# A change to a kernel

A Trainium2 kernel in raw Bass. Each change is traced through the code before it is run; then its result is given, and at the end why.

## The inputs

From the reference program:

~~~python
kernel_name = 'mk_xattn_ffn_d1_seqx_r4_6cc75c'
~~~

The reference program's inputs, by name, type and shape:

~~~text
x: float32 [4, 512, 512]
ctx_2048: float32 [4, 1601, 512]
L0_xattn_q_w: float32 [512, 512]
L0_xattn_q_b: float32 [512]
L0_xattn_k_w: float32 [512, 512]
L0_xattn_k_b: float32 [512]
L0_xattn_v_w: float32 [512, 512]
L0_xattn_v_b: float32 [512]
L0_xattn_k_img_w: float32 [512, 512]
L0_xattn_k_img_b: float32 [512]
L0_xattn_v_img_w: float32 [512, 512]
L0_xattn_v_img_b: float32 [512]
L0_xattn_o_w: float32 [512, 512]
L0_xattn_o_b: float32 [512]
L0_xattn_norm_q_w: float32 [512]
L0_xattn_norm_k_w: float32 [512]
L0_xattn_norm_k_img_w: float32 [512]
L0_ffn_router_w: float32 [32, 512]
L0_ffn_e_bias: float32 [32]
L0_ffn_W_gate: float32 [32, 512, 256]
L0_ffn_W_up: float32 [32, 512, 256]
L0_ffn_W_down: float32 [32, 256, 512]
L0_ffn_shared_gate: float32 [512, 512]
L0_ffn_shared_up: float32 [512, 512]
L0_ffn_shared_down: float32 [512, 512]
~~~

## The kernel

This version passes the check below. Parts that the changes do not touch are left out, as marked.

~~~python
from contextlib import ExitStack
import numpy as np
import concourse.bass as bass
from concourse import mybir
ALU = mybir.AluOpType
ACT = mybir.ActivationFunctionType
F32 = mybir.dt.float32
F16 = mybir.dt.float16
U32 = mybir.dt.uint32
P = 128
BASE = 16512
B, L, D = 4, 512, 512
T = B * L
NC = D // P
HEADS, HD = 16, 32
NG = HEADS // 4
TXT, IMG = 1344, 257
KT = 13
# ... lines 19 to 22 left out
QT = L // P
WS = 256.0
# ... lines 25 to 35 left out
STEPS = NG * KT
# ... lines 37 to 42 stand in the diff
TURN_SLOT = [10, 12, 14, 15]
E, TOPK, CAP, I = 32, 4, 80, 256
GRP, TOPG = 8, 3
NT = T // P
I2 = 512
NI = I2 // P
TROW = D + E
DUMMY = P
BIG = 1000.0
RING = 8
GATHERS = 4
RSCALE = 2.5
WQ, WK, WV, WKI, WVI, WO = range(6)
OB, KB, KW, QB, QW = 0, 1, 3, 5, 6
SG, SU, SD = range(3)
class Memory:
    def __init__(self, nc):
# ... lines 60 to 69 left out
        self.sel = at("sel", 172 * KB_, [P, NG, 2, P], F32)
        self.mxrow = at("mxrow", 176 * KB_, [P, NG, L], F16)
        self.vec = at("vec", 180 * KB_, [P, 7, D], F32)
        self.raw = at("raw", 194 * KB_, [P, 2, D], F32)
        self.hl0 = at("hl0", 198 * KB_, [P, 2, D], F16)
        self.rcp = at("rcp", 200 * KB_, [P, L], F32)
        self.ident = at("ident", 202 * KB_, [P, P], F16)
        self.ones = at("ones", 202 * KB_ + 256, [P, 3, NG, HD], F32)
# ... lines 78 to 80 left out
        self.chk = at("chk", 205 * KB_ + 512, [P, 2, B], F32)
# ... lines 82 to 89 left out
        self.x2t = [at(f"x2t{i}", o * KB_, [P, QT, 2, NC, P], F16) for i, o in enumerate((48, 56, 64, 76))]
        self.x1_last = at("x1_last", 8 * KB_, [P, QT, D], F32)
# ... lines 92 to 97 left out
        self.gt = [at(f"gt{i}", 44 * KB_ + 512 * i, [P, NT, GRP], F32) for i in range(6)]
        self.ex = at("ex", 16 * KB_, [P, D], F32)
        self.rc = at("rc", 18 * KB_, [P, D], F32)
        self.m16 = at("m16", 20 * KB_, [P, NT, E], F16)
        self.c16 = at("c16", 21 * KB_, [P, NT, E], F16)
        self.pv16 = at("pv16", 22 * KB_, [P, NT, E], F16)
        self.rwt = at("rwt", 23 * KB_, [P, 2, NC * E], F16)
        self.rraw = at("rraw", 23 * KB_ + 512, [P, NC * E], F32)
        self.gidx = at("gidx", 47 * KB_, [P, NT, 8], U32)
        self.top8 = at("top8", 47 * KB_ + 512, [P, NT, 8], F32)
        self.identf = at("identf", 206 * KB_, [P, P], F32)
        self.before = at("before", 206 * KB_ + 512, [P, P], F16)
        self.ones16 = at("ones16", 206 * KB_ + 768, [P, P], F16)
        self.io32 = at("io32", 198 * KB_, [P, E], F32)
        self.ebias = at("ebias", 198 * KB_ + 128, [P, E], F32)
        self.ia = at("ia", 198 * KB_ + 256, [CAP, E], F32)
        self.ib = at("ib", 198 * KB_ + 384, [CAP, E], F32)
        self.idx = at("idx", 198 * KB_ + 512, [CAP, E], U32)
        self.wsum = at("wsum", 198 * KB_ + 640, [P, NT], F32)
        self.tok = at("tok", 198 * KB_ + 704, [P, NT], F16)
        self.io8 = at("io8", 198 * KB_ + 736, [P, GRP], F32)
# ... lines 119 to 122 left out
        self.xgt = [at(f"xgt{i}", 124 * KB_ + 512 + 1280 * i, [P, NC, CAP], F32) for i in range(2)]
        self.ht = [at(f"ht{i}", 127 * KB_ + 640 * i, [P, 2, CAP], F32) for i in range(2)]
# ... lines 125 to 131 stand in the diff
        wts, keys, vals, quer, attn, nums, work = (
            m.wts, m.keys, m.vals, m.quer, m.attn, m.nums, m.work)
        sel, mxrow, vec, raw, hl0, rcp, ident = (
            m.sel, m.mxrow, m.vec, m.raw, m.hl0, m.rcp, m.ident)
# ... lines 136 to 142 stand in the diff
        def halves(at):
# ... lines 144 to 152 left out
        junk = work[:, 18 * D:19 * D]
# ... lines 154 to 176 left out
        NUM, DEN, TURN, XTURN = 6, 7, 4, 5
# ... lines 178 to 184 left out
        s_st = [event("s_st0"), event("s_st1")]
        s_i0, s_z0, s_const, s_zero = event("s_i0"), event("s_z0"), event("s_const"), event("s_zero")
# ... lines 187 to 196 left out
        a_sc, a_exp, a_av, a_img = event("a_sc"), event("a_exp"), event("a_av"), event("a_img")
        a_sum, a_den, a_ni, a_nt = event("a_sum"), event("a_den"), event("a_ni"), event("a_nt")
        a_rcp, a_sel = event("a_rcp"), event("a_sel")
# ... lines 200 to 203 left out
                                             event("n_out"))
# ... lines 205 to 210 stand in the diff
        block = ctx.enter_context(nc.Block())
        def upto(eng, sem, n):
            if n > 0:
                eng.wait_ge(sem, n)
# ... lines 215 to 220 left out
        def gn(bb, g):
            return bb * NG + g + 1
        def step(bb, s):
            return bb * STEPS + s + 1
# ... lines 225 to 231 stand in the diff
            return bb * ((KT + 1) // 2 if k % 2 == 0 else KT // 2) + k // 2 + 1
        def passes(p):
            return [(p * B + b, b) for b in range(B)]
# ... lines 235 to 237 left out
        def _(sp):
# ... lines 239 to 251 left out
            def residual(q, b, j):
                if j >= 2:
                    sp.wait_ge(n_norm, xn(q, j - 2))
                upto(sp, s_st[j % 2], 16 * ((q * QT + j) // 2))
                sp.dma_start(xres[j % 2], d["x"][b * L + j * P:b * L + (j + 1) * P, :]).then_inc(s_xres[j % 2], 16)
            def store(q, b, j):
                sp.wait_ge(o_out, xn(q, j))
                sp.dma_start(x1_dram[b * L + j * P:b * L + (j + 1) * P, :], xres[j % 2]).then_inc(s_st[j % 2], 16)
            def store_norm(q, b, j):
                sp.wait_ge(n_norm, xn(q, j))
                sp.dma_start(table[b * L + j * P:b * L + (j + 1) * P, 0:D], xn2[j % 2]).then_inc(s_tab[j % 2], 16)
# ... lines 263 to 268 stand in the diff
                load_weight(WVI)
# ... lines 270 to 319 left out
                bb, b = passes(p)[-1]
                sp.wait_ge(k_mm, slot(bb, SLOTS - 1))
# ... lines 322 to 335 stand in the diff
            pool.memset(ident[:, :], 0.0).then_inc(s_i0, 1)
            pool.wait_ge(s_i0, 1)
            pool.affine_select(out=ident[:, :], in_=ident[:, :], pattern=[[-1, P]], compare_op=ALU.not_equal, fill=1.0,
                               base=0, channel_multiplier=1).then_inc(s_const, 1)
            pool.memset(mhalf, -0.5).then_inc(s_const, 1)
# ... lines 341 to 367 left out
            def one_pass(p):
                for bb, b in passes(p):
                    for i in range(SLOTS):
# ... lines 371 to 373 left out
                        if b > 0 and i in O_SLOT:
# ... lines 375 to 380 stand in the diff
                one_pass(1)
            pool.end_ifs()
        @block.scalar
        def _(act):
# ... lines 385 to 416 left out
            def norm_high(q, j):
                act.wait_ge(n_norm, xn(q, j))
                upto(act, n_turn, xn(q, j) - 2)
                act.copy(xs2[j % 2][:, 0, :], xn2[j % 2]).then_inc(n_hi, 1)
            def norm_store(q, j):
                act.wait_ge(n_turn, xn(q, j))
                upto(act, s_x2[j % 2], 16 * ((q * QT + j) // 2))
                act.copy(x2st[j % 2], ps[:, 7 - j % 2, :].bitcast(F16)).then_inc(n_out, 1)
            def project(p, bb, b):
# ... lines 426 to 433 stand in the diff
                    if i >= 1:
# ... lines 435 to 480 left out
            def one_pass(p):
                for bb, b in passes(p):
# ... lines 483 to 487 left out
                    if p == 1:
# ... lines 489 to 494 stand in the diff
            act.end_ifs()
        @block.vector
        def _(dve):
# ... lines 498 to 570 left out
            def out_low(q, g):
                dve.wait_ge(a_hi, gn(q, g))
                dve.tensor_tensor(attn[:, g, 1, :], nums[:, g, 0, :], attn[:, g, 0, :], ALU.subtract).then_inc(a_lo, 1)
            def out_rows(q, j):
                dve.wait_ge(o_mm, xn(q, j))
                dve.wait_ge(o_bias, xn(q, j))
                dve.scalar_tensor_tensor(xres[j % 2], ps[:, 6 + j % 2, :], 1.0 / WS, xres[j % 2], ALU.mult,
                                         ALU.add).then_inc(o_out, 1)
# ... lines 579 to 582 left out
            def out_norm(q, j):
                dve.wait_ge(n_rs, xn(q, j))
                upto(dve, s_tab[j % 2], 16 * ((q * QT + j) // 2))
                dve.tensor_scalar(xn2[j % 2], xres[j % 2], mvn[j % 2][:, 0:1], rsn[j % 2], ALU.subtract,
                                  ALU.mult).then_inc(n_norm, 1)
            def norm_low(q, j):
                dve.wait_ge(n_hi, xn(q, j))
                dve.tensor_tensor(xs2[j % 2][:, 1, :], xn2[j % 2], xs2[j % 2][:, 0, :], ALU.subtract).then_inc(n_lo, 1)
# ... lines 591 to 648 left out
            def sums_and_results(p, bb, b):
                fl = lambda t: t.rearrange("p h q -> p (h q)")
                for g in range(NG):
# ... lines 652 to 657 left out
                    for n in range(4, KT):
                        s = s0 + n
                        dve.wait_ge(a_exp, unit(bb, 2 * s + 1))
                        cur = fl(prob[:, s % PROBS, :, :])
# ... lines 662 to 667 stand in the diff
                            dve.tensor_tensor(acc, fl(prob[:, (s - 1) % PROBS, :, :]), cur, ALU.add).then_inc(a_sum, 1)
                        else:
                            dve.wait_ge(a_sum, added(bb, g, n - 5))
                            dve.tensor_tensor(acc, acc, cur, ALU.add).then_inc(a_sum, 1)
# ... lines 672 to 678 left out
                dve.wait_ge(a_den, (bb + 1) * NG)
# ... lines 680 to 686 stand in the diff
                for g in range(NG):
                    for h in range(4):
                        for t in range(QT):
                            k = (g * 4 + h) * QT + t
                            bank = 4 * (k % 2)
# ... lines 692 to 743 left out
        def _(pe):
# ... lines 745 to 893 left out
            def attention(bb, b, p):
# ... lines 895 to 949 left out
                def weighted(s):
# ... lines 951 to 966 left out
                    elif n == 3:
                        pe.wait_ge(a_ni, gn(bb, g))
                        numerators(s, P, True, False).then_inc(a_av, 1)
# ... lines 970 to 975 stand in the diff
                            at = (n - 6) * P
                            mm = text_part(g - 1, at, at + P)
                            if n == 9:
                                mm.then_inc(a_den, 1)
                scores(0)
                scores(1)
                for s in range(STEPS):
                    if s + 2 < STEPS:
                        scores(s + 2)
                    weighted(s)
# ... lines 986 to 993 stand in the diff
# ... lines 994 to 996 left out
            pe.wait_ge(s_const, 4)
# ... lines 998 to 1006 left out
def lay_attention(inputs):
# ... lines 1008 to 1018 left out
    return {
        "x": np.asarray(inputs["x"]).reshape(T, D), "ctx": c, "w6": w6, "mark": mark,
        "kb": a["k_b"], "kw": a["norm_k_w"], "vb": a["v_b"].reshape(NG, P).T, "kib": a["k_img_b"],
# ... lines 1022 to 1028 stand in the diff
        wts, vec, nums, attn, sel, rcp, ident, small = m.wts, m.vec, m.nums, m.attn, m.sel, m.rcp, m.ident, m.small
        swt, x2t, hs, oneh, ioS, rt, gt = m.swt, m.x2t, m.hs, m.oneh, m.ioS, m.rt, m.gt
        ex, rc, m16, c16, pv16, rwt, rraw, gidx, top8 = (
            m.ex, m.rc, m.m16, m.c16, m.pv16, m.rwt, m.rraw, m.gidx, m.top8)
        identf, before, ones16, io32, ebias, ia, ib, idx = (
            m.identf, m.before, m.ones16, m.io32, m.ebias, m.ia, m.ib, m.idx)
# ... lines 1035 to 1041 stand in the diff
        spare = nums[:, :, :, :].rearrange("p g s q -> p (g s) q")
        xn = [spare[:, j, :] for j in range(QT)]
# ... lines 1044 to 1052 stand in the diff
        s_sc = event("s_sc")
# ... lines 1054 to 1060 stand in the diff
        e_m16, e_pos, e_oh, e_ar, e_wv, e_idx = (event(n) for n in (
            "e_m16", "e_pos", "e_oh", "e_ar", "e_wv", "e_idx"))
        e_a2 = event("e_a2")
        f_gu, f_e, f_t, f_h, f_hi, f_lo = (event(n) for n in ("f_gu", "f_e", "f_t", "f_h", "f_hi", "f_lo"))
        f_dn, f_ac = event("f_dn"), event("f_ac")
        m_xt, m_xc, m_gu, m_e, m_h, m_ht, m_hc, m_y, m_yf = (event(n) for n in (
            "m_xt", "m_xc", "m_gu", "m_e", "m_h", "m_ht", "m_hc", "m_y", "m_yf"))
        block = ctx.enter_context(nc.Block())
        def upto(eng, sem, n):
# ... lines 1070 to 1076 stand in the diff
            return (32 * k, 6) if k < 4 else (0, 7)
# ... lines 1078 to 1097 stand in the diff
                sp.dma_start(table[(LB + j) * P:(LB + j + 1) * P, 0:D], xn[j]).then_inc(s_tab, 16)
            def load_rows(k):
                upto(sp, s_o, 16 * QT * k)
                sp.dma_start(x1b[:, :, :], x1_dram[k * L:(k + 1) * L, :].rearrange("(j p) n -> p j n", p=P)).then_inc(
                    s_xl, 16)
            def results(k):
                for q in range(QT):
                    j = k * QT + q
                    sp.wait_ge(f_ac, j + 1)
                    sp.dma_start(out[j * P:(j + 1) * P, :], (x1b if k < B - 1 else x1t)[:, q, :]).then_inc(s_o, 16)
# ... lines 1108 to 1119 stand in the diff
            sp.wait_ge(e_ar, 1)
            sp.dma_start(ia[:, :], arow_sb.rearrange("a (s e) -> a s e", e=E)).then_inc(s_ia, 16)
# ... lines 1122 to 1128 left out
        def _(pool):
# ... lines 1130 to 1133 left out
            pool.memset(c16[:, 0, :], 0.0).then_inc(c, 1)
# ... lines 1135 to 1137 left out
            pool.affine_select(out=before[:, :], in_=before[:, :], pattern=[[1, P]], compare_op=ALU.is_gt, fill=0.0,
# ... lines 1139 to 1147 stand in the diff
                pool.tensor_scalar(var, mv[j][:, 1:2], 1.0, 1e-5, ALU.mult, ALU.add).then_inc(s_i0, 1)
# ... lines 1149 to 1151 left out
            pool.iota(ioS[:, :, :], [[1, CAP], [0, E]], base=0, channel_multiplier=0, allow_small_or_imprecise_dtypes=True).then_inc(c, 1)
# ... lines 1153 to 1174 left out
        def _(act):
# ... lines 1176 to 1178 left out
            def gate_tanh(n):
                act.wait_ge(f_gu, n + 1)
                upto(act, f_t, n)
                act.activation(ex[:, :], ps[:, n % 2, :], ACT.Tanh, scale=0.5 / WS).then_inc(f_e, 1)
            def gate_high(n):
                act.wait_ge(f_h, n + 1)
                if n % NI == 0:
                    upto(act, f_dn, n)
                act.copy(hs[:, 0, n % NI, :], rc[:, :]).then_inc(f_hi, 1)
            def norm_high(j):
                act.wait_ge(n_norm, j + 1)
                act.copy(xs[j][:, 0, :], xn[j]).then_inc(n_hi, 1)
            def norm_store(j):
                act.wait_ge(n_turn, j + 1)
                act.copy(x2t[B - 1][:, j, :, :, :].rearrange("p a c k -> p (a c k)"),
                         ps[:, TURN_BANK[j], :].bitcast(F16)).then_inc(n_out, 1)
# ... lines 1195 to 1221 stand in the diff
                act.wait_ge(m_gu, n + 1)
                upto(act, m_h, n)
                act.activation(eg[:, :], ps[0:CAP, 7 if n % 2 == 0 else 0, 0:I], ACT.Tanh, scale=0.5).then_inc(m_e, 1)
# ... lines 1225 to 1240 left out
        def _(dve):
            count = [0]
            def chain(ins):
                count[0] += 1
                ins.then_inc(link, 1)
                dve.wait_ge(link, count[0])
# ... lines 1247 to 1253 stand in the diff
                dve.wait_ge(link, count[0])
                dve.wait_ge(t_mt, g + 1)
                dve.scalar_tensor_tensor(nums[:, g, 0, :], nums[:, g, 1, :], vbias[:, g:g + 1], nums[:, g, 0, :],
                                         ALU.add, ALU.add).then_inc(t_at, 1)
            def out_low(g):
                dve.wait_ge(t_hi, g + 1)
# ... lines 1260 to 1266 stand in the diff
                chain(dve.bn_stats(st6, x1t[:, j, :]))
                dve.bn_aggr(mv[j], st6).then_inc(n_mv, 1)
            def out_norm(j):
                dve.wait_ge(n_rs, j + 1)
                dve.tensor_scalar(xn[j], x1t[:, j, :], mv[j][:, 0:1], rs[j], ALU.subtract, ALU.mult).then_inc(n_norm, 1)
            def norm_low(j):
                dve.wait_ge(n_hi, j + 1)
                TT(xs[j][:, 1, :], xn[j], xs[j][:, 0, :], ALU.subtract).then_inc(n_lo, 1)
            def gate(n):
                dve.wait_ge(f_e, n + 1)
                upto(dve, f_lo, n)
                dve.scalar_tensor_tensor(rc[:, :], ex[:, :], 1.0, ps[:, n % 2, :], ALU.add, ALU.mult).then_inc(f_t, 1)
                dve.wait_ge(f_t, n + 1)
                dve.scalar_tensor_tensor(rc[:, :], rc[:, :], 0.5 / WS / WS, ps[:, 2 + n % 2, :], ALU.mult,
                                         ALU.mult).then_inc(f_h, 1)
# ... lines 1282 to 1342 stand in the diff
                chain(ins)
            def top_index(values):
                for j in range(NT):
                    ins = dve.max_index(gidx[:, j, :], top8[:, j, :], values[:, j, :])
                chain(ins)
# ... lines 1348 to 1439 stand in the diff
                dve.tensor_copy(xgt[n % 2][:, :, :].rearrange("p c s -> p (c s)"), ps[:, 6, 0:NC * CAP]).then_inc(m_xc, 1)
            def hidden(n):
                gu = ps[0:CAP, 7 if n % 2 == 0 else 0, :]
                dve.wait_ge(m_e, n + 1)
# ... lines 1444 to 1451 stand in the diff
                    rows_copy(n + 2)
# ... lines 1453 to 1455 left out
        def _(pe):
# ... lines 1457 to 1485 left out
            def route(j):
                if j >= LB:
                    pe.wait_ge(n_out, j - LB + 1)
                return product(ps[:, ROUTER, j * E:(j + 1) * E], lambda a, c: x2t[j // QT][:, j % QT, a, c, :],
                               lambda z, c: rwt[:, z, c * E:(c + 1) * E], NC)
            def gate_up(n):
                bk, it = n // NI, n % NI
                upto(pe, f_h, n - 1)
                for w, bank in ((SG, n % 2), (SU, 2 + n % 2)):
                    mm = product(ps[:, bank, :], lambda a, c: swt[w][:, a, c * D + it * P:c * D + (it + 1) * P],
                                 lambda z, c: x2t[bk][:, :, z, c, :], NC)
                mm.then_inc(f_gu, 1)
# ... lines 1498 to 1504 left out
            def down_first(bk):
# ... lines 1506 to 1508 left out
                for q in range(2):
                    upto(pe, f_ac, bk * 4 + q - 1)
                    down_part(bk, q, range(NI - 1))
# ... lines 1512 to 1521 stand in the diff
                for k in range(CAP * E // 512):
                    row, bank = slot_row(k)
# ... lines 1524 to 1585 stand in the diff
# ... lines 1586 to 1610 left out
# ... lines 1611 to 1616 stand in the diff
# ... lines 1617 to 1630 left out
def build(nc, d, out):
    x1_dram = nc.dram_tensor("x1", (T, D), F32).ap()
# ... lines 1633 to 1640 stand in the diff
# ... lines 1641 to 1649 left out
~~~

## The check

Each version is built for the chip and then run in the instruction-level simulator with its race detector on. The run must end, and the outputs must be finite and agree with the reference within bounds. A version can fail by a data race, a semaphore race, a deadlock, NaN or inf, wrong values, a read of memory that it has not written, or a refusal by the build. The simulator fills memory that was never written with NaN and refuses most reads of bytes that still belong to an earlier tile. The race detector takes semaphore waits and drains, with what follows from them, as order. Queue order serves between TensorE's matmuls and transposes, except in the row-tile case below; on another engine it does not order a compute instruction's write after an earlier compute instruction's read, whatever the distance. It also counts as data races, when nothing orders them, two engines on one PSUM bank and 32-partition quadrant, reads included; two matmuls from different row tiles of one tiling mode into one bank and quadrant; and two Pool instructions in which different Q7 cores both read or both write the same 16 partitions, the cores being counted from each operand's start partition. A wait on an engine's compute instruction covers its earlier compute instructions. Most reads of SBUF or PSUM bytes last written under another tensor's name are refused, padding included.

## Change 1, to the kernel above

~~~diff
--- before.py
+++ after.py
@@ -37,6 +37,8 @@
 UNITS = 2 * STEPS
 PROBS = 4
 ADDS = 9
+PRODUCT_SUMS = 2
+SEL_BANK = [(0, 2), (1, 3), (4, 5), (6, 7)]
 HALF = L // 2
 NORM_SLOT = [8, 9, 12, 13]
 LOW_SLOT = [9, 10, 13, 14]
@@ -125,7 +127,7 @@
         self.eg = at("eg", 128 * KB_ + 512, [CAP, I], F32)
         self.hh = at("hh", 129 * KB_ + 512, [CAP, I], F32)
         self.yf = [at(f"yf{i}", (108 + 2 * i) * KB_, [CAP, D], F32) for i in range(2)]
-def attention_program(nc, m, d, x1_dram, x2_dram, table, out):
+def attention_program(nc, m, d, x1_dram, x2_dram, table, out, s_turned, s_xr):
     with ExitStack() as ctx:
         def event(name):
             return ctx.enter_context(nc.semaphore(name))
@@ -136,7 +138,7 @@
         ones, mark, mx, small, chk, vb2, flag = (
             m.ones, m.mark, m.mx, m.small, m.chk, m.vb2, m.flag)
         swt, sstage = m.swt, m.sstage
-        ps = ctx.enter_context(nc.psum_tensor("ps", [P, 8, 512], F32))
+        ps = m.ps
         prob = work[:, 0:16 * D].rearrange("p (s h q) -> p s h q", s=PROBS, h=4)
         sums = [work[:, 16 * D:20 * D].rearrange("p (h q) -> p h q", h=4),
                 attn[:, :, :, :].rearrange("p g s q -> p (g s q)").bitcast(F32).rearrange("p (h q) -> p h q", h=4)]
@@ -205,6 +207,7 @@
         s_tab, s_x2 = [event("s_tab0"), event("s_tab1")], [event("s_x20"), event("s_x21")]
         s_fw = [event(f"s_fw{i}") for i in range(3)]
         f_wlo = event("f_wlo")
+        l_bias = event("l_bias")
         f_chk, f_sum, f_flag = event("f_chk"), event("f_sum"), event("f_flag")
         m_sc, m_max, m_neg, m_turn, m_row = (event("m_sc"), event("m_max"), event("m_neg"), event("m_turn"),
                                              event("m_row"))
@@ -225,7 +228,7 @@
         def unit(bb, u):
             return bb * UNITS + u + 1
         def added(bb, g, a):
-            return (bb * NG + g) * ADDS + a + 1
+            return (bb * NG + g) * ADDS + a + 1 - PRODUCT_SUMS * (bb // B)
         def rows_of(n):
             return LAST if n == 1 else P
         def loads(bb, k):
@@ -263,6 +266,18 @@
             def store_turned(q, b, j):
                 sp.wait_ge(n_out, xn(q, j))
                 sp.dma_start(x2_dram[b * L + j * P:b * L + (j + 1) * P, :], x2st[j % 2]).then_inc(s_x2[j % 2], 16)
+            def last_loads(p, bb):
+                sp.wait_ge(f_wlo, 3 * p + 2)
+                sp.dma_start(m.x1_last[:, :, :], d["x"][(B - 1) * L:B * L, :].rearrange(
+                    "(j p) n -> p j n", p=P)).then_inc(s_xr, 16)
+                for j in range(2):
+                    for sem in (s_st, s_tab, s_x2):
+                        sp.wait_ge(sem[j], 16 * (p + 1) * (B - 1) * QT // 2)
+                sp.wait_ge(a_sc, step(bb, STEPS - 1))
+                for k in range(B - 1):
+                    sp.dma_start(m.x2t[k][:, :, :, :, :].rearrange("p j a c k -> p j (a c k)"),
+                                 x2_dram[k * L:(k + 1) * L, :].rearrange("(j p) n -> p j n", p=P)).then_inc(
+                        s_turned[min(k, 1)], 16)
             def one_pass(p):
                 load_weight(WKI)
                 load_ctx(p * B, 0, 0)
@@ -322,14 +337,17 @@
                 sp.wait_ge(v_mm, kvn(bb, KT - 1))
                 for i in range(3):
                     sp.dma_start(sstage[i][:, :], d["w3"][i]).then_inc(s_fw[i], 16)
-                for j in range(2):
-                    for sem in (s_st, s_tab, s_x2):
-                        sp.wait_ge(sem[j], 16 * (p + 1) * (B - 1) * QT // 2)
+                last_loads(p, bb)
             one_pass(0)
             sp.wait_ge(s_zero, 32)
             sp.wait_ge(f_flag, 1)
             with sp.If(sp.value_load(flag[0:1, 0:1], min_val=0, max_val=1) > 0):
+                sp.wait_ge(s_turned[0], 16)
+                sp.wait_ge(s_turned[1], 32)
+                sp.wait_ge(l_bias, QT)
                 one_pass(1)
+                sp.wait_ge(s_turned[0], 32)
+                sp.wait_ge(s_turned[1], 64)
             sp.end_ifs()
         @block.gpsimd
         def _(pool):
@@ -375,6 +393,11 @@
                             add_bias(out_batch(bb - 1), O_SLOT.index(i))
                         if b > 0 and i - 1 in O_SLOT:
                             out_scale(out_batch(bb - 1), O_SLOT.index(i - 1))
+                bb, b = passes(p)[-1]
+                pool.wait_ge(s_xr, 16 * (p + 1))
+                pool.wait_ge(a_den, gn(bb, NG - 1))
+                for j in range(QT):
+                    pool.tensor_tensor(m.x1_last[:, j, :], m.x1_last[:, j, :], vec[:, OB, :], ALU.add).then_inc(l_bias, 1)
             one_pass(0)
             pool.wait_ge(f_flag, 1)
             with pool.If(pool.value_load(flag[0:1, 0:1], min_val=0, max_val=1) > 0):
@@ -426,8 +449,11 @@
                 q = out_batch(bb - 1) if b else None
                 if bb > 0:
                     act.wait_ge(a_av, step(bb - 1, STEPS - 2))
-                    act.wait_ge(a_sum, added(bb - 1, NG - 1, ADDS - 2))
-                    act.wait_ge(a_den, gn(bb - 1, NG - 2))
+                    if b > 0:
+                        act.wait_ge(a_sum, added(bb - 1, NG - 1, ADDS - 2))
+                        act.wait_ge(a_den, gn(bb - 1, NG - 2))
+                    else:
+                        act.wait_ge(a_den, gn(bb - 1, NG - 1))
                 for i in range(SLOTS):
                     if i >= 2 and i - 2 in KV_AT:
                         value_out(bb, KV_AT[i - 2])
@@ -489,6 +515,8 @@
                         act.wait_ge(m_row, bb - B + 1)
                     exponentials(bb, b)
             one_pass(0)
+            act.wait_ge(a_rcp, B)
+            act.activation(junk, rcp[:, :], ACT.Copy, accum_out=chk[:, 0, B - 1:B]).then_inc(f_chk, 1)
             act.wait_ge(f_flag, 1)
             with act.If(act.value_load(flag[0:1, 0:1], min_val=0, max_val=1) > 0):
                 one_pass(1)
@@ -662,6 +690,8 @@
                         if n == KT - 1:
                             dve.wait_ge(a_av, step(bb, s))
                             dve.tensor_copy(nums[:, g, 0, :], ps[:, NUM, :]).then_inc(a_nt, 1)
+                        if b == B - 1 and g == NG - 1 and n >= KT - PRODUCT_SUMS:
+                            continue
                         if n == 4:
                             if g >= 2:
                                 dve.wait_ge(a_den, gn(bb, g - 2))
@@ -680,7 +710,8 @@
                 dve.reciprocal(rcp[:, :], ps[:, DEN, :]).then_inc(a_rcp, 1)
             def check_sums(b):
                 dve.wait_ge(a_rcp, b + 1)
-                dve.tensor_reduce(chk[:, 0, b:b + 1], rcp[:, :], mybir.AxisListType.X, ALU.add).then_inc(f_chk, 1)
+                if b < B - 1:
+                    dve.tensor_reduce(chk[:, 0, b:b + 1], rcp[:, :], mybir.AxisListType.X, ALU.add).then_inc(f_chk, 1)
                 dve.tensor_reduce(chk[:, 1, b:b + 1], rcp[:, :], mybir.AxisListType.X, ALU.min).then_inc(f_chk, 1)
             def maxima(bb):
                 n0 = (bb - B) * HEADS * QT
@@ -970,6 +1001,10 @@
                         mixed_text(s - 1, 0, L).then_inc(a_av, 1)
                     else:
                         numerators(s, P, False, n == KT - 1).then_inc(a_av, 1)
+                        if b == B - 1 and g == NG - 1 and n >= KT - PRODUCT_SUMS:
+                            for h in range(4):
+                                pe.matmul(ps[h * HD:(h + 1) * HD, DEN, :], ones[:, 0, g, :],
+                                          prob[:, s % PROBS, h, :], start=False, stop=False)
                         if g > 0 and 6 <= n < 10:
                             if n == 6:
                                 pe.wait_ge(a_sum, added(bb, g - 1, ADDS - 1))
@@ -986,8 +1021,14 @@
                 if b + 1 < B:
                     key(bb + 1, 0)
                     value(bb + 1, 0)
-                pe.wait_ge(a_sum, added(bb, NG - 1, ADDS - 1))
+                    pe.wait_ge(a_sum, added(bb, NG - 1, ADDS - 1))
+                else:
+                    pe.wait_ge(a_sum, added(bb, NG - 1, ADDS - 1 - PRODUCT_SUMS))
                 text_part(NG - 1, 0, L, last=True).then_inc(a_den, 1)
+                if b == B - 1:
+                    pe.wait_ge(a_rcp, bb + 1)
+                    for t, bank in ((1, SEL_BANK[0][0]), (0, SEL_BANK[0][1])):
+                        pe.matmul(ps[:, bank, :], sel[:, 0, t, :], rcp[:, :], start=True, stop=True)
             def one_pass(p):
                 for bb, b in passes(p):
                     project(bb, b)
@@ -1022,7 +1063,7 @@
         "kiw": a["norm_k_img_w"], "vib": a["v_img_b"].reshape(NG, P).T, "qb": a["q_b"], "qw": a["norm_q_w"],
         "ob": a["o_b"],
     }
-def ffn_program(nc, m, d, x1_dram, x2_dram, table, out):
+def ffn_program(nc, m, d, x1_dram, table, out, s_turned):
     with ExitStack() as ctx:
         def event(name):
             return ctx.enter_context(nc.semaphore("f_" + name))
@@ -1035,7 +1076,7 @@
         wsum, tok, io8, sio, wring, xg, xgt, ht, eg, hh, yf = (
             m.wsum, m.tok, m.io8, m.sio, m.wring, m.xg, m.xgt, m.ht, m.eg, m.hh, m.yf)
         arow_sb = m.arow[:, :]
-        ps = ctx.enter_context(nc.psum_tensor("f_ps", [P, 8, 512], F32))
+        ps = m.ps
         mhalf, vbias = small[:, 16:17], small[:, 20:24]
         st6, mv, var, rs = small[:, 25:31], [small[:, 32 + 2 * j:34 + 2 * j] for j in range(QT)], small[:, 44:45], \
             [small[:, 40 + j:41 + j] for j in range(QT)]
@@ -1044,9 +1085,9 @@
         xs = [spare[:, QT + j, :].bitcast(F16).rearrange("p (s n) -> p s n", s=2) for j in range(QT)]
         x1t, x1b = m.x1_last, m.x1_block
         LB = (B - 1) * QT
-        s_r, s_xr = event("s_r"), event("s_xr")
+        s_r = event("s_r")
         s_xl = event("s_xl")
-        s_x2, s_tab = [event("s_x20"), event("s_x21")], event("s_tab")
+        s_tab = event("s_tab")
         s_o, s_ia, s_wt = event("s_o"), event("s_ia"), event("s_wt")
         s_ring = [event(f"s_ring{i}") for i in range(RING)]
         s_g = [event(f"s_g{i}") for i in range(GATHERS)]
@@ -1054,7 +1095,7 @@
         s_const, s_i0 = event("s_const"), event("s_i0")
         r_lo = event("r_lo")
         t_sel, t_mt, t_at, t_hi, t_lo = (event(n) for n in ("t_sel", "t_mt", "t_at", "t_hi", "t_lo"))
-        t_bias, t_mm, t_out = event("t_bias"), event("t_mm"), event("t_out")
+        t_mm, t_out = event("t_mm"), event("t_out")
         n_mv, n_rs = event("n_mv"), event("n_rs")
         n_norm, n_hi, n_lo, n_turn, n_out = (event(n) for n in ("n_norm", "n_hi", "n_lo", "n_turn", "n_out"))
         e_r, e_ez, link = event("e_r"), event("e_ez"), event("link")
@@ -1070,7 +1111,6 @@
             if n > 0:
                 eng.wait_ge(sem, n)
         ROUTER, POSITION = 6, 7
-        SEL_BANK = [(0, 2), (1, 3), (4, 5), (6, 7)]
         OUT_BANK = [4, 5, 7, 4]
         TURN_BANK = [5, 7, 4, 5]
         def slot_row(k):
@@ -1078,20 +1118,13 @@
         N_CONST = 10
         @block.sync
         def _(sp):
-            def load_turned(b):
-                sp.dma_start(x2t[b][:, :, :, :, :].rearrange("p j a c k -> p j (a c k)"),
-                             x2_dram[b * L:(b + 1) * L, :].rearrange("(j p) n -> p j n", p=P)).then_inc(s_x2[min(b, 1)], 16)
             def load_expert(n):
                 sp.dma_start(wring[n % RING][:, :], d["wx"][n]).then_inc(s_ring[n % RING], 16)
-            sp.dma_start(x1t[:, :, :], d["x"][(B - 1) * L:B * L, :].rearrange("(j p) n -> p j n", p=P)).then_inc(s_xr, 16)
-            load_turned(0)
             sp.dma_start(rraw[:, :], d["rw"]).then_inc(s_r, 16)
             sp.dma_start(ebias[:, :], d["ebias"].partition_broadcast(P)).then_inc(s_r, 16)
-            load_turned(1)
-            load_turned(2)
             for n in (0, 1, 2, 4, 5):
                 load_expert(n)
-            sp.wait_ge(t_sel, NG)
+            sp.wait_ge(t_sel, NG - 1)
             load_expert(3)
             for j in range(QT):
                 sp.wait_ge(n_norm, j + 1)
@@ -1108,12 +1141,12 @@
             load_rows(0)
             results(0)
             load_rows(1)
+            sp.wait_ge(f_gu, 2 * NI)
+            load_expert(7)
+            results(1)
+            load_rows(2)
             sp.wait_ge(e_wv, 1)
             sp.dma_start(table[0:T, D:TROW].rearrange("(j p) n -> p j n", p=P), rt[5][:, :, :]).then_inc(s_wt, 16)
-            results(1)
-            load_rows(2)
-            sp.wait_ge(f_gu, 2 * NI)
-            load_expert(7)
             sp.wait_ge(f_gu, 3 * NI)
             load_expert(6)
             results(2)
@@ -1139,9 +1172,6 @@
                                base=0, channel_multiplier=-1).then_inc(c, 1)
             pool.iota(io8[:, :], [[1, GRP]], base=0, channel_multiplier=0, allow_small_or_imprecise_dtypes=True).then_inc(c, 1)
             pool.iota(io32[:, :], [[1, E]], base=0, channel_multiplier=0, allow_small_or_imprecise_dtypes=True).then_inc(c, 1)
-            pool.wait_ge(s_xr, 16)
-            for j in range(QT):
-                pool.tensor_tensor(x1t[:, j, :], x1t[:, j, :], vec[:, OB, :], ALU.add).then_inc(t_bias, 1)
             for j in range(QT):
                 pool.wait_ge(n_mv, j + 1)
                 upto(pool, n_rs, j)
@@ -1195,27 +1225,29 @@
             for g in range(NG):
                 out_high(g)
             gate_tanh(0)
-            norm_high(0)
             gate_high(0)
-            norm_high(1)
-            norm_store(0)
-            norm_high(2)
-            norm_store(1)
-            norm_high(3)
-            norm_store(2)
-            norm_store(3)
+            gate_tanh(1)
+            gate_high(1)
+            for j in range(QT):
+                norm_high(j)
+            for j in range(QT):
+                norm_store(j)
+            gate_tanh(2)
+            gate_high(2)
             act.wait_ge(e_r, 1)
             act.activation(rt[0][:, :, :].rearrange("p j e -> p (j e)"), ps[:, ROUTER, :], ACT.Exp,
                            scale=-1.0 / WS).then_inc(e_ez, 1)
-            for n in range(1, 15):
+            for n in range(3, 13):
                 gate_tanh(n)
                 gate_high(n)
+            gate_tanh(13)
             act.wait_ge(e_a2, NT)
             for k in range(CAP * E // 512):
                 row, bank = slot_row(k)
                 cp = act.copy(arow_sb[:, k * 512:(k + 1) * 512], ps[row:row + 1, bank, :])
             cp.then_inc(e_ar, 1)
-            for n in range(15, 4 * NI):
+            gate_high(13)
+            for n in range(14, 4 * NI):
                 gate_tanh(n)
                 gate_high(n)
             def expert_tanh(n):
@@ -1247,7 +1279,7 @@
             TT = dve.tensor_tensor
             def weigh(g):
                 image, text = SEL_BANK[g]
-                dve.wait_ge(t_sel, g + 1)
+                upto(dve, t_sel, g)
                 count[0] += 1
                 TT(nums[:, g, 1, :], nums[:, g, 1, :], ps[:, image, :], ALU.mult).then_inc(link, 1)
                 TT(nums[:, g, 0, :], nums[:, g, 0, :], ps[:, text, :], ALU.mult).then_inc(t_mt, 1)
@@ -1260,7 +1292,6 @@
                 TT(attn[:, g, 1, :], nums[:, g, 0, :], attn[:, g, 0, :], ALU.subtract).then_inc(t_lo, 1)
             def out_rows(j):
                 dve.wait_ge(t_mm, j + 1)
-                dve.wait_ge(t_bias, j + 1)
                 dve.scalar_tensor_tensor(x1t[:, j, :], ps[:, OUT_BANK[j], :], 1.0 / WS, x1t[:, j, :], ALU.mult,
                                          ALU.add).then_inc(t_out, 1)
                 dve.wait_ge(t_out, j + 1)
@@ -1282,61 +1313,17 @@
             def gate_low(n):
                 dve.wait_ge(f_hi, n + 1)
                 TT(hs[:, 1, n % NI, :], rc[:, :], hs[:, 0, n % NI, :], ALU.subtract).then_inc(f_lo, 1)
-            def residual(bk):
-                if bk < B - 1:
+            def residual(bk, *tiles):
+                if bk < B - 1 and tiles[0] == 0:
                     dve.wait_ge(s_xl, 16 * (bk + 1))
-                for q in range(4):
+                for q in tiles:
                     dve.wait_ge(f_dn, bk * 4 + q + 1)
                     xq = (x1b if bk < B - 1 else x1t)[:, q, :]
                     dve.scalar_tensor_tensor(xq, ps[:, 4 + q % 2, :], 1.0 / WS, xq, ALU.mult, ALU.add).then_inc(f_ac, 1)
-            dve.memset(ia[:, :], 0.0).then_inc(s_const, 1)
-            weigh(0)
-            weigh(1)
-            out_low(0)
-            weigh(2)
-            out_low(1)
-            weigh(3)
-            dve.wait_ge(s_r, 32)
-            chain(dve.tensor_scalar(rwt[:, 0, :], rraw[:, :], WS, None, ALU.mult))
-            dve.scalar_tensor_tensor(rwt[:, 1, :], rraw[:, :], WS, rwt[:, 0, :], ALU.mult, ALU.subtract).then_inc(r_lo, 1)
-            out_low(2)
-            out_low(3)
-            out_rows(0)
-            out_norm(0)
-            gate(0)
-            norm_low(0)
-            gate_low(0)
-            out_rows(1)
-            out_norm(1)
-            norm_low(1)
-            out_rows(2)
-            out_norm(2)
-            norm_low(2)
-            out_rows(3)
-            out_norm(3)
-            norm_low(3)
             fl = lambda t: t[:, :, :].rearrange("p j e -> p (j e)")
             scores, sc, masked, mask, tmp, wv = rt
-            dve.wait_ge(s_const, N_CONST)
-            dve.wait_ge(e_ez, 1)
-            chain(dve.tensor_scalar(fl(tmp), fl(scores), 1.0, None, ALU.add))
-            chain(dve.reciprocal(fl(scores), fl(tmp)))
-            chain(TT(sc[:, :, :], scores[:, :, :], ebias[:, :].unsqueeze(1).to_broadcast([P, NT, E]), ALU.add))
             q4 = sc[:, :, :].rearrange("p j (g k) -> p (j g) k", k=4)
             G = [fl(t) for t in gt]
-            chain(TT(G[0], q4[:, :, 0], q4[:, :, 1], ALU.max))
-            gate(1)
-            chain(TT(G[1], q4[:, :, 0], q4[:, :, 1], ALU.min))
-            gate_low(1)
-            chain(TT(G[2], q4[:, :, 2], q4[:, :, 3], ALU.max))
-            chain(TT(G[3], q4[:, :, 2], q4[:, :, 3], ALU.min))
-            chain(TT(G[4], G[0], G[2], ALU.max))
-            gate(2)
-            chain(TT(G[5], G[0], G[2], ALU.min))
-            gate_low(2)
-            chain(TT(G[0], G[1], G[3], ALU.max))
-            chain(TT(G[1], G[5], G[0], ALU.max))
-            chain(TT(G[2], G[4], G[1], ALU.add))
             def top(values):
                 for j in range(NT):
                     ins = dve.max(top8[:, j, :], values[:, j, :])
@@ -1348,92 +1335,147 @@
             def is_rank(dst, r, iota, n):
                 chain(TT(dst[:, :, :], gt[5][:, :, r:r + 1].to_broadcast([P, NT, n]),
                          iota[:, :].unsqueeze(1).to_broadcast([P, NT, n]), ALU.is_equal))
-            gate(3)
-            top(gt[2])
-            gate_low(3)
-            top_index(gt[2])
-            chain(dve.tensor_copy(gt[5][:, :, :], gidx[:, :, :]))
-            is_rank(gt[0], 0, io8, GRP)
-            is_rank(gt[1], 1, io8, GRP)
-            chain(TT(gt[0][:, :, :], gt[0][:, :, :], gt[1][:, :, :], ALU.add))
-            is_rank(gt[1], 2, io8, GRP)
-            chain(TT(gt[0][:, :, :], gt[0][:, :, :], gt[1][:, :, :], ALU.add))
-            gate(4)
-            residual(0)
-            gate_low(4)
-            chain(TT(masked[:, :, :].rearrange("p j (g k) -> p (j g) k", k=4), q4,
-                     G[0].unsqueeze(2).to_broadcast([P, NT * GRP, 4]), ALU.mult))
-            chain(dve.tensor_scalar(fl(masked), fl(masked), 0.0, None, ALU.add))
-            gate(5)
-            top(masked)
-            gate_low(5)
-            top_index(masked)
-            gate(6)
-            chain(dve.tensor_copy(gt[5][:, :, :], gidx[:, :, :]))
-            is_rank(mask, 0, io32, E)
-            gate_low(6)
-            is_rank(tmp, 1, io32, E)
-            chain(TT(mask[:, :, :], mask[:, :, :], tmp[:, :, :], ALU.add))
-            is_rank(tmp, 2, io32, E)
-            gate(7)
-            chain(TT(mask[:, :, :], mask[:, :, :], tmp[:, :, :], ALU.add))
-            is_rank(tmp, 3, io32, E)
-            gate_low(7)
-            chain(TT(mask[:, :, :], mask[:, :, :], tmp[:, :, :], ALU.add))
-            chain(dve.tensor_copy(fl(m16), fl(mask)))
-            for j in range(1, NT):
-                chain(TT(c16[:, j, :], c16[:, j - 1, :], m16[:, j - 1, :], ALU.add))
-                if j == 5:
-                    gate(8)
-            dve.sem_inc(e_m16, 1)
-            chain(TT(fl(tmp), fl(scores), fl(mask), ALU.mult))
-            chain(dve.tensor_reduce(wsum[:, :], tmp[:, :, :], mybir.AxisListType.X, ALU.add))
-            chain(dve.tensor_scalar(wsum[:, :], wsum[:, :], 1e-20, None, ALU.add))
-            chain(dve.reciprocal(wsum[:, :], wsum[:, :]))
-            chain(dve.scalar_tensor_tensor(wv[:, :, :], tmp[:, :, :], RSCALE, wsum[:, :].unsqueeze(2).to_broadcast([P, NT, E]),
-                                           ALU.mult, ALU.mult))
-            residual(1)
-            gate_low(8)
-            dve.wait_ge(e_pos, 1)
-            chain(dve.scalar_tensor_tensor(fl(tmp), ps[:, POSITION, :], float(CAP), fl(mask), ALU.is_lt, ALU.mult))
-            chain(dve.scalar_tensor_tensor(fl(masked), ps[:, POSITION, :], -BIG, fl(tmp), ALU.add, ALU.mult))
-            chain(dve.tensor_scalar(fl(pv16), fl(masked), BIG, None, ALU.add))
+            def also(dst, src):
+                chain(TT(dst[:, :, :], dst[:, :, :], src[:, :, :], ALU.add))
+            def counted(a, z):
+                for j in range(a, z):
+                    chain(TT(c16[:, j, :], c16[:, j - 1, :], m16[:, j - 1, :], ALU.add))
             def one_hot(j):
                 if j >= 2:
                     dve.wait_ge(e_a2, j - 1)
                 TT(oneh[:, j % 2, :, :], ioS[:, :, :], pv16[:, j, :].unsqueeze(1).to_broadcast([P, CAP, E]),
                    ALU.is_equal).then_inc(e_oh, 1)
+            dve.memset(ia[:, :], 0.0).then_inc(s_const, 1)
+            weigh(0)
+            weigh(1)
+            out_low(0)
+            weigh(2)
+            out_low(1)
+            weigh(3)
+            out_low(2)
+            dve.wait_ge(s_r, 32)
+            chain(dve.tensor_scalar(rwt[:, 0, :], rraw[:, :], WS, None, ALU.mult))
+            dve.scalar_tensor_tensor(rwt[:, 1, :], rraw[:, :], WS, rwt[:, 0, :], ALU.mult, ALU.subtract).then_inc(r_lo, 1)
+            out_low(3)
+            gate(0)
+            gate_low(0)
+            gate(1)
+            out_rows(0)
+            gate_low(1)
+            out_norm(0)
+            out_rows(1)
+            norm_low(0)
+            out_norm(1)
+            out_rows(2)
+            norm_low(1)
+            out_norm(2)
+            out_rows(3)
+            norm_low(2)
+            out_norm(3)
+            norm_low(3)
+            gate(2)
+            dve.wait_ge(s_const, N_CONST)
+            dve.wait_ge(e_ez, 1)
+            chain(dve.tensor_scalar(fl(tmp), fl(scores), 1.0, None, ALU.add))
+            gate_low(2)
+            chain(dve.reciprocal(fl(scores), fl(tmp)))
+            chain(TT(sc[:, :, :], scores[:, :, :], ebias[:, :].unsqueeze(1).to_broadcast([P, NT, E]), ALU.add))
+            gate(3)
+            chain(TT(G[0], q4[:, :, 0], q4[:, :, 1], ALU.max))
+            chain(TT(G[1], q4[:, :, 0], q4[:, :, 1], ALU.min))
+            gate_low(3)
+            chain(TT(G[2], q4[:, :, 2], q4[:, :, 3], ALU.max))
+            chain(TT(G[3], q4[:, :, 2], q4[:, :, 3], ALU.min))
+            chain(TT(G[4], G[0], G[2], ALU.max))
+            chain(TT(G[5], G[0], G[2], ALU.min))
+            gate(4)
+            chain(TT(G[0], G[1], G[3], ALU.max))
+            chain(TT(G[1], G[5], G[0], ALU.max))
+            chain(TT(G[2], G[4], G[1], ALU.add))
+            top(gt[2])
+            residual(0, 0, 1)
+            top_index(gt[2])
+            chain(dve.tensor_copy(gt[5][:, :, :], gidx[:, :, :]))
+            is_rank(gt[0], 0, io8, GRP)
+            residual(0, 2)
+            is_rank(gt[1], 1, io8, GRP)
+            also(gt[0], gt[1])
+            is_rank(gt[1], 2, io8, GRP)
+            also(gt[0], gt[1])
+            chain(TT(masked[:, :, :].rearrange("p j (g k) -> p (j g) k", k=4), q4,
+                     G[0].unsqueeze(2).to_broadcast([P, NT * GRP, 4]), ALU.mult))
+            residual(0, 3)
+            chain(dve.tensor_scalar(fl(masked), fl(masked), 0.0, None, ALU.add))
+            gate_low(4)
+            top(masked)
+            gate(5)
+            top_index(masked)
+            gate_low(5)
+            chain(dve.tensor_copy(gt[5][:, :, :], gidx[:, :, :]))
+            is_rank(mask, 0, io32, E)
+            is_rank(tmp, 1, io32, E)
+            also(mask, tmp)
+            gate(6)
+            is_rank(tmp, 2, io32, E)
+            gate_low(6)
+            also(mask, tmp)
+            is_rank(tmp, 3, io32, E)
+            also(mask, tmp)
+            chain(dve.tensor_copy(fl(m16), fl(mask)))
+            gate(7)
+            counted(1, 6)
+            gate_low(7)
+            counted(6, NT)
+            dve.sem_inc(e_m16, 1)
+            gate(8)
+            chain(TT(fl(tmp), fl(scores), fl(mask), ALU.mult))
+            chain(dve.tensor_reduce(wsum[:, :], tmp[:, :, :], mybir.AxisListType.X, ALU.add))
+            chain(dve.tensor_scalar(wsum[:, :], wsum[:, :], 1e-20, None, ALU.add))
+            chain(dve.reciprocal(wsum[:, :], wsum[:, :]))
+            residual(1, 0, 1)
+            chain(dve.scalar_tensor_tensor(wv[:, :, :], tmp[:, :, :], RSCALE, wsum[:, :].unsqueeze(2).to_broadcast([P, NT, E]),
+                                           ALU.mult, ALU.mult))
+            dve.wait_ge(e_pos, 1)
+            chain(dve.scalar_tensor_tensor(fl(tmp), ps[:, POSITION, :], float(CAP), fl(mask), ALU.is_lt, ALU.mult))
+            residual(1, 2)
+            chain(dve.scalar_tensor_tensor(fl(masked), ps[:, POSITION, :], -BIG, fl(tmp), ALU.add, ALU.mult))
+            chain(dve.tensor_scalar(fl(pv16), fl(masked), BIG, None, ALU.add))
+            residual(1, 3)
             dve.wait_ge(s_tab, 16 * QT)
             one_hot(0)
             one_hot(1)
+            gate_low(8)
+            one_hot(2)
+            one_hot(3)
             chain(TT(fl(wv), fl(wv), fl(tmp), ALU.mult))
             dve.sem_inc(e_wv, 1)
-            for n in range(9, 13):
+            for n in range(9, 12):
                 gate(n)
-                if n < 12:
-                    gate_low(n)
-                one_hot(2 * (n - 8))
-                one_hot(2 * (n - 8) + 1)
-            residual(2)
-            gate_low(12)
+                one_hot(2 * n - 14)
+                gate_low(n)
+                one_hot(2 * n - 13)
+            gate(12)
             one_hot(10)
             one_hot(11)
+            residual(2, 0, 1)
+            one_hot(12)
+            residual(2, 2)
+            one_hot(13)
+            residual(2, 3)
+            gate_low(12)
+            one_hot(14)
+            one_hot(15)
             gate(13)
             gate_low(13)
-            for j in (12, 13):
-                one_hot(j)
-            gate(14)
-            gate_low(14)
-            for j in (14, 15):
-                one_hot(j)
-            gate(15)
-            gate_low(15)
             dve.wait_ge(s_ia, 16)
             chain(dve.tensor_scalar(ib[:, :], ia[:, :], 0.0, None, ALU.is_equal))
             chain(dve.tensor_scalar(ib[:, :], ib[:, :], sio[0:CAP, 0:1], None, ALU.mult))
             chain(dve.scalar_tensor_tensor(ib[:, :], ia[:, :], float(T), ib[:, :], ALU.add, ALU.add))
             dve.tensor_copy(idx[:, :], ib[:, :]).then_inc(e_idx, 1)
-            residual(3)
+            gate(14)
+            gate_low(14)
+            gate(15)
+            gate_low(15)
             def rows_copy(n):
                 dve.wait_ge(m_xt, n + 1)
                 upto(dve, m_gu, n - 1)
@@ -1444,8 +1486,9 @@
                 upto(dve, m_ht, n)
                 chain(dve.scalar_tensor_tensor(hh[:, :], eg[:, :], 1.0, gu[:, 0:I], ALU.add, ALU.mult))
                 dve.scalar_tensor_tensor(hh[:, :], hh[:, :], 0.5, gu[:, I:2 * I], ALU.mult, ALU.mult).then_inc(m_h, 1)
-            for n in range(2):
-                rows_copy(n)
+            rows_copy(0)
+            rows_copy(1)
+            residual(3, 0, 1, 2, 3)
             hidden(0)
             for n in range(E):
                 if n + 2 < E:
@@ -1512,10 +1555,9 @@
                 pe.wait_ge(f_lo, bk * NI + NI)
                 for q in range(2):
                     down_part(bk, q, (NI - 1,)).then_inc(f_dn, 1)
-            def down_last(bk):
-                for q in range(2, 4):
-                    pe.wait_ge(f_ac, bk * 4 + q - 1)
-                    down_part(bk, q, range(NI)).then_inc(f_dn, 1)
+            def down_next(bk, q):
+                pe.wait_ge(f_ac, bk * 4 + q - 1)
+                down_part(bk, q, range(NI)).then_inc(f_dn, 1)
             def slots_of(j):
                 pe.wait_ge(e_oh, j + 1)
                 flat = oneh[:, j % 2, :, :].rearrange("p s e -> p (s e)")
@@ -1524,62 +1566,60 @@
                     mm = pe.matmul(ps[row:row + 1, bank, :], tok[:, j:j + 1], flat[:, k * 512:(k + 1) * 512],
                                    start=(j == 0), stop=(j == NT - 1))
                 mm.then_inc(e_a2, 1)
-            for g in range(NG):
+            for g in range(1, NG):
                 spread(g)
-            pe.wait_ge(t_mt, 1)
-            pe.wait_ge(s_x2[0], 16)
+            pe.wait_ge(s_turned[0], 16)
             gate_up(0)
+            pe.wait_ge(t_mt, 2)
+            gate_up(1)
             for j in range(QT):
                 output(j)
             pe.wait_ge(r_lo, 1)
-            pe.wait_ge(t_mt, NG)
             for j in range(QT):
                 route(j)
-            pe.wait_ge(s_x2[1], 32)
-            for j in range(QT, 2 * QT):
+            pe.wait_ge(s_turned[1], 32)
+            for j in range(QT, 3 * QT):
                 route(j)
-            turn_out(0)
-            turn_out(1)
-            for j in range(2 * QT, 3 * QT):
-                route(j)
-            turn_out(2)
-            turn_out(3)
+            for j in range(QT):
+                turn_out(j)
+            gate_up(2)
             for j in range(3 * QT, NT):
                 rt_last = route(j)
             rt_last.then_inc(e_r, 1)
-            for n in range(1, 5):
-                gate_up(n)
+            gate_up(3)
+            gate_up(4)
             down_first(0)
-            down_last(0)
+            down_next(0, 2)
+            down_next(0, 3)
             for n in range(5, 9):
                 gate_up(n)
             down_first(1)
-            down_last(1)
             pe.wait_ge(s_const, N_CONST)
             pe.wait_ge(e_m16, 1)
             flat = lambda t: t[:, :, :].rearrange("p j e -> p (j e)")
             pe.wait_ge(e_ez, 1)
             pe.matmul(ps[:, POSITION, :], before[:, :], flat(m16), start=True, stop=False)
             pe.matmul(ps[:, POSITION, :], ones16[:, :], flat(c16), start=False, stop=True).then_inc(e_pos, 1)
+            down_next(1, 2)
+            down_next(1, 3)
+            slots_of(0)
+            slots_of(1)
             for n in range(9, 13):
                 gate_up(n)
-                slots_of(2 * (n - 9))
-                slots_of(2 * (n - 9) + 1)
+                slots_of(2 * n - 16)
+                slots_of(2 * n - 15)
             down_first(2)
-            slots_of(8)
-            slots_of(9)
-            down_last(2)
             slots_of(10)
             slots_of(11)
-            gate_up(13)
+            down_next(2, 2)
+            down_next(2, 3)
             slots_of(12)
             slots_of(13)
-            gate_up(14)
+            gate_up(13)
             slots_of(14)
             slots_of(15)
+            gate_up(14)
             gate_up(15)
-            down_first(3)
-            down_last(3)
             def turn_rows(n):
                 pe.wait_ge(s_g[n % GATHERS], 16 * (n // GATHERS + 1))
                 upto(pe, m_xc, n)
@@ -1611,6 +1651,9 @@
             pe.wait_ge(e_ar, 1)
             turn_rows(0)
             turn_rows(1)
+            down_first(3)
+            down_next(3, 2)
+            down_next(3, 3)
             gate_up_rows(0)
             for n in range(E):
                 if n + 1 < E:
@@ -1633,8 +1676,12 @@
     x2_dram = nc.dram_tensor("x2t_rows", (T, 2 * D), F16).ap()
     table = nc.dram_tensor("table", (T + DUMMY, TROW), F32).ap()
     m = Memory(nc)
-    attention_program(nc, m, d, x1_dram, x2_dram, table, out)
-    ffn_program(nc, m, d, x1_dram, x2_dram, table, out)
+    with ExitStack() as ctx:
+        m.ps = ctx.enter_context(nc.psum_tensor("ps", [P, 8, 512], F32))
+        s_turned = [ctx.enter_context(nc.semaphore(n)) for n in ("s_turned0", "s_turned1")]
+        s_xr = ctx.enter_context(nc.semaphore("s_xr"))
+        attention_program(nc, m, d, x1_dram, x2_dram, table, out, s_turned, s_xr)
+        ffn_program(nc, m, d, x1_dram, table, out, s_turned)
 def kernel(**inputs):
     import concourse.bacc as bacc
     from concourse.bass_utils import run_bass_kernel_spmd
~~~

### Trace

1. Hunks in order.
- PRODUCT_SUMS=2 and SEL_BANK become global.
- One shared `m.ps` replaces two PSUM tensors. `s_turned` becomes shared between the two programs, and `s_xr` is created in `build` for attention; `l_bias` is new.
- `added` subtracts 2 per earlier pass.
- SP gets `last_loads`: x1_last and x2t[0..2] are loaded inside attention. The second pass has extra waits.
- Pool adds the output bias to x1_last, incrementing `l_bias`.
- ACT's waits at the start of a second pass change. ACT also takes the last `chk[:,0,3]` sum, through `junk`.
- DVE skips two adds in the last group. PE adds those two tiles straight into DEN (bank 7).
- PE issues the group 0 selection matmuls into banks 0 and 2 at the end of attention.
- FFN: SP loads are removed and `t_sel` drops to NG-1. The Pool bias and `t_bias` go. The ACT, DVE and PE sequences are reordered, and `weigh` waits `t_sel` for g only.
- `build` owns the shared objects.

2. Do the sum counts still agree? With b=3, g=3, DVE skips n=11 and n=12. The adds for n=4..10 remain, 7 of them, with indices 0..6. PE waits `added(bb, 3, 9-1-2)` = index 6. For bb=3 that is 15*9+7=142, exactly the number of increments made. In the second pass, bb=4, g=0, a=0 gives 16*9+1-2=143, the next increment. The counts close.

3. Are tiles 11 and 12 kept until the new DEN matmuls read them? `numerators(...).then_inc(a_av, 1)` is signalled before them. Steps 50 and 51 sit in slots 2 and 3, and no later step of this batch takes them. Within attention the next writers are in pass 1, where SP waits `a_den, bb * NG` and ACT now waits `a_den, gn(bb-1, NG-1)`, both 16. That increment is on `text_part(NG-1, 0, L, last=True)`, issued after these matmuls, and TensorE matmuls complete in program order. The operands are F32 from SBUF with K=128 and M=32. The output starts at 0, 32, 64 or 96, a legal column tile. `start=False` does not clear the bits that the earlier groups set.

4. Does the ACT copy into `junk` hit a live buffer? `junk` is work columns 18D..19D, inside sums[0], used by group 2. ACT waits `a_rcp, B`. The reciprocal follows a_den for all four groups, so PE has read sums[0]. The `chk[:,0,3]` column has one writer, since DVE is limited to `b < B - 1`. `check_sums` and the ACT copy together still bring f_chk to 8. Where f_chk is waited on is left out.

5. x1_last: SP loads it (`s_xr` 16), Pool waits `s_xr, 16*(p+1)` and adds the bias four times, giving l_bias=4. Before pass 1 SP waits `l_bias, QT`, so the reload is ordered. x2t[0..2] lie at 48..72 KiB. What lived there is left out of the print. SP waits the v_mm and a_sc ends before those loads. Semaphore totals: s_turned[0]=16 and s_turned[1]=32 after one pass, which FFN waits; a second pass makes 32 and 64 and is waited in the branch.

6. The selection of group 0. PE waits `a_rcp, bb+1`, then writes `SEL_BANK[0]`=(0,2). The scores in those banks have been exponentiated, because the numerators needed them. FFN's `weigh(0)` has `upto(dve, t_sel, 0)`, so no wait. Its order after the PE writes rests on the end of the attention block, which the rcp-to-spread hand-over also crossed before. For g=1..3, `for g in range(1, NG): spread(g)` yields t_sel 1, 2, 3, which matches `upto(dve, t_sel, g)` and SP's NG-1.

7. Who frees banks 0 and 2 after `weigh(0)`? DVE reads them:
`TT(nums[:, g, 1, :], ..., ps[:, image, :], ALU.mult)` with image=0, and
`TT(nums[:, g, 0, :], ..., ps[:, text, :], ALU.mult).then_inc(t_mt, 1)` with text=2.
PE's first FFN writer is `gate_up(0)`, for n=0: `upto(pe, f_h, -1)` waits for nothing, and the products go to bank `n % 2`=0 and `2 + n % 2`=2. The previous code had `pe.wait_ge(t_mt, 1)` before it. That line is removed. The new sequence is spread(1..3), `pe.wait_ge(s_turned[0], 16)`, `gate_up(0)`, and only then `pe.wait_ge(t_mt, 2)`.

8. Can another wait order them? s_turned[0] is raised by an x2t load issued in the attention block, before `weigh(0)`; it says nothing of FFN's DVE. The spreads go to banks 1,3, 4,5 and 6,7, none used by an earlier FFN group, so nothing in the printed lines gives spread cause to wait for DVE. The body of `spread` is left out, but t_mt was waited explicitly after all four spreads before. The block boundary orders only what came before both. So DVE's reads of banks 0 and 2 and PE's writes to them, all 128 partitions, are unordered. The Trainium skill's PSUM page says two engines on one bank and quadrant need a semaphore, and that the hardware does not arbitrate. `first_mm` also overwrites the selection values that `weigh(0)` needs.

9. Neighbouring banks. `gate_up(1)` writes 1 and 3 after t_mt≥2, which covers `weigh(1)`. The removed `t_mt, NG` wait guarded ROUTER bank 6 against `weigh(3)`. `output(j)` precedes `route`, and it consumes low halves: `out_low(3)` on DVE follows `weigh(3)`. The wait inside `output` is left out, but the dependence is natural. The t_mt fault does not rest on this.

10. Deadlock in the new orders? ACT holds `gate_high(13)` behind `e_a2, NT`. DVE issues one_hot(15) before `gate(13)`, and PE issues slots_of(15) after `gate_up(13)`, which needs f_h 12, made by `gate(11)`. It closes. `turn_rows(1)` needs m_xc 1 from `rows_copy(0)`. DVE reaches that after `gate(15)`, whose matmuls PE has already issued. `down_first(3)` needs f_ac 11 and 12 from residual(2). It closes.

11. SP: `f_gu, 8` before `results(1)`. PE reaches `gate_up(7)` needing only block 0 residuals, and load_rows(1) is already issued. After results(1) comes load_rows(2), then `e_wv`, which needs one_hot(3) and thus e_a2 2; PE runs slots_of(0) and (1) after down_next(1,3). No cycle.

12. Weighing: counts, prob lifetime, x1_last and the new orders hold on the printed lines. Met first is the unguarded write of `gate_up(0)` into banks 0 and 2 beside `weigh(0)`'s reads. It is independent of values, and a race detector should report it before any comparison. The forecast is a data race in PSUM; the residual doubt is the unseen body of `spread`.

Verdict before the run: it fails with a data race (chance of passing: 8 in 100).

### Result

The version failed with a data race.

~~~text
PsumBankConflict: PSUM bank conflict (core 0): DVE READ(ps) and the earlier PE WRITE(ps) both use PSUM bank 0, partitions 0-31, and nothing orders them: the earlier instruction is PE instruction #6351 and engine DVE is only synchronized with PE instructions through #6339.
Prior Instruction I-29448 :  PE Matmult out=[dt.float32@ps_set:[[4096, 128], [1, 512]]] in=[dt.float16@x2t0_76_set+128:[[4096, 128], [1024, 4], [1, 128]], dt.float16@sg_70_set+2560:[[4096, 128], [1, 128]]] start_tensor_calc=False stop_tensor_calc=False tile_size=(128, 128) tile_position=(0, 0) 
Current Instruction I-28742 : DVE TensorTensor out=[dt.float32@nums_54_set+512:[[4096, 128], [1, 512]]] in=[dt.float32@nums_54_set+512:[[4096, 128], [1, 512]], dt.float32@ps_set:[[4096, 128], [1, 512]]] op=AluOpType.mult  update:S[f_link]++1
~~~

## Trying a fix

Steps 7 and 8 found this fault. DVE I-28742 is the image read of `weigh(0)`; PE I-29448, instruction #6351, is a matmul of `gate_up(0)` on bank 0. DVE is synchronized only through PE #6339. A wait for `t_mt` 1 before `gate_up(0)` must cover both reads.

~~~diff
--- before.py
+++ after.py
@@ -1569,4 +1569,5 @@
             for g in range(1, NG):
                 spread(g)
+            pe.wait_ge(t_mt, 1)
             pe.wait_ge(s_turned[0], 16)
             gate_up(0)
~~~

`t_mt` reaches 1 on the second product of `weigh(0)`, which also covers the first, so banks 0 and 2 are read before `gate_up(0)` writes them. `weigh(0)` waits for no FFN matmul, so no cycle forms, and no count changes. Banks 1 and 3 have `t_mt` 2. The remaining risk is a later fault hidden in the reordered FFN, chiefly where wait bodies are left out; the printed counts and bank hand-overs appear to close. Chance of passing: 84 in 100.

The patched version passed the check.

The pass confirms that the added wait closes the reported conflict and that the simulator met no other fault; the patched version was not run on a chip. The patch cures the fault: both reads of `weigh(0)` now come before `gate_up(0)`. It gives up only the overlap of those two; the reordered sequences and the moved loads stay. Below `pe.wait_ge(s_turned[0], 16)` the wait would serve equally.

## Why change 1 failed

The rule, from the message and the Trainium skill's PSUM page: a TensorE write and a VectorE read of one bank and quadrant need an order between them.

Before the change, `pe.wait_ge(t_mt, 1)` stood ahead of `gate_up(0)` and supplied it.

A chip is exposed too: overlap raises `PSUM_COLLISION`, and an early `gate_up(0)` overwrites selection values. How often that would happen was not measured.

The trace in hindsight. Steps 7 and 8 decided it: the removed wait, banks 0 and 2, and no substitute in `s_turned[0]`.

Step 11 is false in "`gate_up(7)` needing only block 0 residuals": its `upto(pe, f_h, n - 1)` also waits for `f_h` 6, from `gate(5)`. DVE reaches `gate(5)` before any `residual(1, ...)`, so no cycle follows.

Recounted and right: 142 and 143 in step 2, `f_h` 12 and `f_ac` 11 and 12 in step 10.

Steps 6, 8 and 9 rested on the unprinted block boundary and the left-out bodies of `spread` and `output`. The pass of the patched version settles, in the simulator and for the branch that the run took (whether the second pass ran is not shown), the doubts about counts, the `x2t` loads, and removing `t_mt, NG`. No second fault was named.

To carry over. When a producer moves to an earlier program and several waits are thinned out, list each PSUM bank's next writer and check that it is still ordered after that bank's last reader, by its own wait or by what another wait carries; a wait on a DMA load into SBUF that was issued before that read does not stand in for it.
